# A change to a kernel

A Trainium2 kernel in raw Bass. Each change is traced through the code before it is run; then its result is given, and at the end why.

## The inputs

The reference program's inputs, by name, type and shape:

~~~text
x: float32 [6250, 64]
src: int32 [100000]
dst: int32 [100000]
edge_attr_32: float32 [100000, 32]
edge_type_2: int32 [100000]
L0_gnn_relation_emb: float32 [2, 64]
L0_gnn_att_w: float32 [128, 1]
L0_gnn_att_b: float32 [1]
L0_gnn_W_w: float32 [64, 64]
L0_gnn_W_b: float32 [64]
L1_gnn_ew1: float32 [160, 64]
L1_gnn_eb1: float32 [64]
L1_gnn_ew2: float32 [64, 64]
L1_gnn_eb2: float32 [64]
L1_gnn_nw1: float32 [128, 64]
L1_gnn_nb1: float32 [64]
L1_gnn_nw2: float32 [64, 64]
L1_gnn_nb2: float32 [64]
~~~

## The kernel

This version passes the check below. Parts that the changes do not touch are left out, as marked.

~~~python
import concourse.bass as bass
from concourse import mybir
from contextlib import ExitStack
# ... lines 4 to 9 stand in the diff
N = 6250
E = 100000
D = 64
A = 32
P = 128
HI = -(-N // P)
TG = 16
# ... lines 17 to 20 left out
WIN = 2 * P
NB = HI + 1
B2 = 3 * NB // 4
ST = 832
SG = ST // TG
SS = ST + TG
FULL = E // P
R = D + A + 4
KEY, DST, TYP0, TYP1 = range(D + A, R)
TT = 7
C7 = 7
# ... lines 32 to 37 stand in the diff
EPS = 1e-05
assert (EG - 1) * GE + TAIL * TG == E and HI == C7 * NC and TT * P >= ST
assert (E + (P - 1) * HI + HI) // P <= ST and EG % 2 == 1 and SG % 2 == 0
assert HI * P == 8 * EJ and FULL * P <= E and ST - FULL >= 0
def bass_gnn_two_layers(nc, x, src, dst, attr, etype, rel, att_w, att_b, WT, W_b,
                        ew1, eb1, ew2, eb2, nw1, nb1, nw2, nb2, out):
    sorted_rec = nc.dram_tensor("sorted_rec", (P * SS, R), f32, kind="Internal").ap()
    q_table = nc.dram_tensor("q_table", (HI * P, D), f32, kind="Internal").ap()
# ... lines 46 to 49 left out
    with ctx:
        def sb(name, shape, dt=f32):
            return ctx.enter_context(nc.sbuf_tensor(name, shape, dt))
        def sem(name):
            return ctx.enter_context(nc.semaphore(name))
        def sems(name, n):
            return [sem(f"{name}{k}") for k in range(n)]
        def merged(ap):
            return ap.rearrange("p a b -> p (a b)")
# ... lines 59 to 62 left out
        sort_buf = sb("sort_buf", [P, HI * 3 * D // 2])
# ... lines 64 to 69 left out
        attr_in = [sb(f"attr_in{s}", [P, TG, A]) for s in range(2)]
        rec = [sb(f"rec{s}", [P, TG, R]) for s in range(2)]
# ... lines 72 to 77 left out
        win_i = sb("win_i", [P, EG], i32)
        far = sb("far", [P, 1])
        outside = sb("outside", [P, 1])
        slow_i = sb("slow_i", [P, 1], i32)
        count = sb("count", [P, NB])
# ... lines 83 to 89 stand in the diff
        ones = sb("ones", [P, P])
        start = sb("start", [P, NB])
        in_group = [sb(f"in_group{s}", [P, NB], bf16) for s in range(2)]
        total = sb("total", [P, NB])
        tiles_i = sb("tiles_i", [P, NB], i32)
        tiles_j = sb("tiles_j", [P, NB], i32)
# ... lines 96 to 98 left out
        reset = of_sort(NB * (TG + 1)).rearrange("p (b k) -> p b k", b=NB)
        marks = of_sort(NB * (TG + 1)).rearrange("p (b k) -> p b k", b=NB)
        ranks = of_sort(NB * (TG + 1)).rearrange("p (b k) -> p b k", b=NB)
        picked = of_sort(NB * (TG)).rearrange("p (b k) -> p b k", b=NB)
        off = picked[:, 0:EG, :]
        base = sb("base", [P, NB])
# ... lines 105 to 110 left out
        t_cmp = merged(ranks)[:, 0:2 * TT * (HI - 1)].rearrange("p (t b) -> p t b", b=HI - 1)
        t_hi = sb("t_hi", [P, 2, TT])
        t_slot = sb("t_slot", [P, TT])
        t_out = sb("t_out", [P, 2, TT], i32)
        tile_hi = sb("tile_hi", [1, TT * P], i32)
        tile_slot = sb("tile_slot", [1, TT * P], i32)
        gidx = [sb(f"gidx{s}", [P, TG], i32) for s in range(2)]
# ... lines 118 to 123 stand in the diff
        both = [sb(f"both{s}", [P, TG, 2 * D]) for s in range(2)]
        zeros = sb("zeros", [P, 512], bf16)
        zero_rec = sb("zero_rec", [P, 1, R])
        acc0 = sb("acc0", [P, HI + SLOTS, 2 * D])
        junk_dve, junk_act, hi_h = (merged(acc0[:, 8 * n:8 * n + 4, :]).bitcast(bf16)[:, 0:EJ] for n in range(3))
        xs = sb("xs", [P, HI, D])
        att = sb("att", [P, 2, HI])
        xw = sb("xw", [P, HI])
# ... lines 132 to 147 left out
        ptab = sb("ptab", [P, HI, D])
        acc1 = sb("acc1", [P, HI + 3 * L1B, W])
        aggr = [sb(f"aggr{s}", [P, C7, W]) for s in range(2)]
        part = [hot_all[:, 0, r * C7 * D:(r + 1) * C7 * D].rearrange("p (h d) -> p h d", d=D) for r in range(2)]
        th = [merged(both[s][:, 0:4, :])[:, 0:C7 * D].rearrange("p (h d) -> p h d", d=D) for s in range(2)]
        tmp = merged(both[0][:, 4:8, :])[:, 0:C7 * D].rearrange("p (h d) -> p h d", d=D)
        mean = sb("mean", [P, C7])
# ... lines 155 to 160 stand in the diff
        attrT = [acc0[:, 8 * s:8 * s + 4, :] for s in range(2)]
        hrow = [merged(acc0[:, 16 + 10 * s:16 + 10 * s + 9, :])[:, 0:TG * W].rearrange("p (t w) -> p t w", w=W) for s in range(2)]
        hotT = acc0[:, 36:52, :]
        q_out = merged(acc0[:, 0:25, :])[:, 0:HI * D].rearrange("p (h d) -> p h d", d=D)
        hidT, nT = ([hot_all[0:W, n, 8 * P * s:8 * P * s + C7 * P] for s in range(2)] for n in range(2))
        psum = ctx.enter_context(nc.psum_tensor("psum", [P, 8, 512], f32))
        banks = psum[:, :, :].rearrange("p b n -> p (b n)")
# ... lines 168 to 173 stand in the diff
        memset_done = sem("memset_done")
        tail_zeroed = sem("tail_zeroed")
        zeroed = sem("zeroed")
# ... lines 177 to 196 left out
        att_ready = sem("att_ready")
        srec0_in = sems("srec0_in", 2)
        hot0_ready = sem("hot0_ready")
# ... lines 200 to 205 stand in the diff
        n_T1c = sem("n_T1c")
        n_lin = sem("n_lin")
        n_th = sem("n_th")
# ... lines 209 to 215 left out
        n_q = sem("n_q")
        q_stored = sem("q_stored")
        srec1_in = sems("srec1_in", 2)
        idx1_ready = sem("idx1_ready")
        rows1_in = sems("rows1_in", 2)
        hot1_ready = sem("hot1_ready")
        attr_packed = sem("attr_packed")
        attrT_done = sem("attrT_done")
        attrT_copied = sem("attrT_copied")
        hotT_done = sem("hotT_done")
        hotT_copied = sem("hotT_copied")
        pre_done = sem("pre_done")
        pre_added = sem("pre_added")
# ... lines 229 to 231 left out
        ones_set = sem("ones_set")
# ... lines 233 to 246 left out
        at = {}
        block = ctx.enter_context(nc.Block())
        def zero_last_tiles(eng, start, stop, done):
            eng.wait_ge(prep, at["ends"])
            eng.wait_ge(tail_zeroed, 16)
            ends = [eng.alloc_register(f"end{k}") for k in range(C7)]
            with eng.Fori(start, stop) as i:
                eng.load(ends, ends_i[0:1, bass.ts(i, C7)])
                for k in range(C7):
                    end = eng.snap(ends[k], min_val=0, max_val=ST - 1)
                    eng.dma_start(by_tile[:, bass.ds(end, 1), :], zero_rec[:, :, :]).then_inc(done, 16)
        @block.vector
        def _(dve):
            def chain(semaphore, start=0):
                n = [0]
                def step(ins):
                    n[0] += 1
                    ins.then_inc(semaphore, 1)
                    dve.wait_ge(semaphore, start + n[0])
                return step, n
# ... lines 267 to 318 left out
            def rank(g, s, n_slot):
# ... lines 320 to 337 left out
                if n_slot is not None:
                    dve.wait_ge(scattered[s], 16 * TG * n_slot)
                dve.scalar_tensor_tensor(place[s][:, :], pos_j[:, :], float(SS), pos_k[:, :], ALU.mult, ALU.add).then_inc(place_ready, 1)
# ... lines 341 to 348 left out
            def split_window(g, s, n_slot):
# ... lines 350 to 354 left out
                dve.wait_ge(xwin_in[s], 16 * (1 if n_slot is None else n_slot + 1))
                hi, mid, lo = (xpart[s][:, k, :, :] for k in range(3))
# ... lines 357 to 361 left out
            def indices(g, s, n_slot):
                if n_slot is not None:
                    dve.wait_ge(x_gathered[s], 16 * TG * n_slot)
                dve.tensor_copy(gidx[s][:, :], meta[:, bass.ts(g, TG), 1]).then_inc(xidx_ready, 1)
            def places(fast):
                def group(g, s, n_slot):
# ... lines 368 to 379 left out
            slow = dve.value_load(slow_i[0:1, 0:1], min_val=0, max_val=P)
# ... lines 381 to 386 left out
            dve.wait_ge(memset_done, MEMSETS)
# ... lines 388 to 405 left out
            dve.memset(acc0[:, :, :], 0.0).then_inc(added0, 1)
# ... lines 407 to 413 left out
            def edges0(g, s, n_slot, first):
                dve.wait_ge(srec0_in[s], 16 * n_slot)
                if not first:
                    dve.wait_ge(sums0, g - 1)
                hot_matrix(s, rec[s][:, :, KEY]).then_inc(hot0_ready, 1)
            def add0(g, s):
# ... lines 420 to 423 left out
                dve.tensor_tensor(view, banks[:, 2048 * s:2048 * s + SLOTS * 2 * D], view, ALU.add).then_inc(added0, 1)
# ... lines 425 to 427 left out
            with dve.Fori(1, SG // 2) as i:
                for s in range(2):
                    edges0(2 * i + s, s, i + 1, False)
# ... lines 431 to 436 stand in the diff
                nstep(dve.tensor_tensor(target, rows, mean[:, :].unsqueeze(2).to_broadcast([P, C7, D]), ALU.subtract))
                nstep(dve.tensor_tensor(tmp[:, :, :], target, target, ALU.mult))
                nstep(dve.tensor_reduce(var[b][:, :], tmp[:, :, :], AX.X, ALU.add))
                nstep(dve.tensor_scalar(var[b][:, :], var[b][:, :], 1.0 / D, EPS, ALU.mult, ALU.add))
            def scale(target, b):
# ... lines 442 to 447 stand in the diff
                    dve.wait_ge(n_th, c + 1)
                    step(dve.tensor_tensor(rows, rows, xs[:, chunks[c], :], ALU.add))
                    centre(step, rows, x1[:, chunks[c], 0:D], c % 2)
                    at["var", c] = n[0]
                if 1 <= c <= NC:
# ... lines 453 to 470 stand in the diff
                        dve.wait_ge(h_ready, 4 * g + q - 7)
                    dve.tensor_tensor(pre[s][:, 4 * q:4 * q + 4, :],
                                      psum[:, 6 + q % 2, 0:4 * D].rearrange("p (t d) -> p t d", d=D),
                                      qrow[s][:, 4 * q:4 * q + 4, :], ALU.add).then_inc(pre_added, 1)
            def add1(g):
                h0 = dve.value_load(tile_hi[0:1, bass.ds(g * TG, 1)], min_val=0, max_val=HI - 1)
                dve.wait_ge(sums1, g + 1)
# ... lines 478 to 497 stand in the diff
                    dve.wait_ge(f_out, c - 1)
                dve.tensor_tensor(hidT[c % 2][0:D, :].rearrange("p (b n) -> p b n", b=2), psum[0:D, 4:6, 0:CW // 2],
                                  x1T[0:D, c * CW:(c + 1) * CW].rearrange("p (b n) -> p b n", b=2), ALU.add).then_inc(f_sum, 1)
            step, n = chain(f_step)
            dve.wait_ge(sums1, SG)
            add_nodes(0)
            for c in range(NC + 1):
                if c + 1 < NC:
                    add_nodes(c + 1)
                if c < NC:
                    rows = th[0][:, :, :]
# ... lines 509 to 513 left out
                if c >= 1:
                    dve.wait_ge(f_rstd, c)
                    scale(xs[:, chunks[c - 1], :], (c - 1) % 2).then_inc(f_ready, 1)
        @block.sync
        def _(sp):
            sp.wait_ge(memset_done, 3)
            for a, t, done in ((src, src_i, src_loaded), (dst, dst_i, loaded), (etype, typ_i, loaded)):
                full = a[0:(EG - 1) * GE].rearrange("(g p k) -> p g k", p=P, k=TG)
                sp.dma_start(t[:, 0:EG - 1, :], full).then_inc(done, 16)
                sp.dma_start(t[0:TAIL, EG - 1, :], a[(EG - 1) * GE:E].rearrange("(p k) -> p k", k=TG)).then_inc(done, 16)
# ... lines 524 to 526 left out
            sp.dma_start(xs[:, 0:HI - 1, :], x[0:last, :].rearrange("(h p) d -> p h d", p=P)).then_inc(node_in, 16)
            sp.dma_start(xs[0:N - last, HI - 1, :], x[last:N, :]).then_inc(node_in, 16)
            sp.dma_start(attw_b[:, :, :], att_w.rearrange("(h d) o -> o h d", h=2).to_broadcast([P, 2, D])).then_inc(node_in, 16)
            sp.dma_start(attb_b[:, :], att_b.unsqueeze(0).to_broadcast([P, 1])).then_inc(node_in, 16)
            sp.dma_start(rel_b[:, :, :], rel.unsqueeze(0).to_broadcast([P, 2, D])).then_inc(node_in, 16)
# ... lines 532 to 537 left out
            for q in range(4):
                sp.dma_start(ec_blk[A * q:A * (q + 1), q, :], ew1[2 * D:2 * D + A, :]).then_inc(node_in, 16)
            attr_v = attr.rearrange("e a -> (e a)")
            def load_attr(g, s):
                sp.dma_start(merged(attr_in[s][:, :, :]),
                             attr_v[bass.ts(g, GE * A)].rearrange("(p n) -> p n", p=P)).then_inc(attr_loaded[s], 16)
            def load_window(g, s):
                first = sp.value_load(win_i[0:1, bass.ds(g, 1)], min_val=0, max_val=N - WIN)
                sp.dma_start(xwin[s][:, :, :], x[bass.ds(first, WIN), :].rearrange("(w p) d -> p w d", p=P)).then_inc(xwin_in[s], 16)
            for s in range(2):
                load_attr(s, s)
            sp.wait_ge(prep, at["windows"])
# ... lines 550 to 552 left out
            def loads(fast):
# ... lines 554 to 561 left out
                sp.dma_start(merged(attr_in[0][0:TAIL, :, :]),
                             attr_v[(EG - 1) * GE * A:E * A].rearrange("(p n) -> p n", p=TAIL)).then_inc(attr_loaded[0], 16)
# ... lines 564 to 566 left out
            sp.wait_ge(prep, at["slow"])
            slow = sp.value_load(slow_i[0:1, 0:1], min_val=0, max_val=P)
# ... lines 569 to 572 left out
            sp.wait_ge(prep, at["table"])
# ... lines 574 to 580 left out
            def load_sorted0(g, s):
                sp.dma_start(merged(rec[s][:, :, :]), by_lane[:, bass.ts(g, TG * R)]).then_inc(srec0_in[s], 16)
            def load_sorted1(g, s):
                sp.dma_start(srec1[s], by_tile[:, bass.ts(g, TG), D:R]).then_inc(srec1_in[s], 16)
            for s in range(2):
                load_sorted0(s, s)
            with sp.Fori(1, SG // 2) as i:
# ... lines 588 to 597 stand in the diff
                sp.dma_start(q_table.rearrange("(h p) d -> p h d", p=P)[:, c * C7:(c + 1) * C7, :],
                             q_out[:, c * C7:(c + 1) * C7, :]).then_inc(q_stored, 16)
            with sp.Fori(1, SG // 2) as i:
                for s in range(2):
                    sp.wait_ge(hot1_ready, 2 * i + s - 1)
                    sp.wait_ge(attr_packed, 2 * i + s - 1)
                    load_sorted1(2 * i + s, s)
            for c in range(NC):
                sp.wait_ge(f_ready, c + 1)
                rows = min(C7 * P, N - c * C7 * P)
                full = rows // P
                o = out[c * C7 * P:c * C7 * P + full * P, :].rearrange("(h p) d -> p h d", p=P)
                sp.dma_start(o, xs[:, c * C7:c * C7 + full, :]).then_inc(stored, 16)
                if rows % P:
                    sp.dma_start(out[N - rows % P:N, :], xs[0:rows % P, HI - 1, :]).then_inc(stored, 16)
            sp.wait_ge(stored, 16 * (NC + 1))
        @block.gpsimd
        def _(pool):
            pool.memset(src_i[:, EG - 1, :], HI * P).then_inc(memset_done, 1)
            pool.memset(dst_i[:, EG - 1, :], N - 1).then_inc(memset_done, 1)
            pool.memset(typ_i[:, EG - 1, :], 0).then_inc(memset_done, 1)
            pool.memset(zero_rec[:, :, :], 0.0).then_inc(memset_done, 1)
            pool.iota(iota_b[:, :], [[1, NB]], base=0, channel_multiplier=0,
                      allow_small_or_imprecise_dtypes=True).then_inc(memset_done, 1)
# ... lines 622 to 628 stand in the diff
            pool.memset(zeros[:, :], 0.0).then_inc(memset_done, 1)
            pool.memset(ec_blk[:, :, :], 0.0).then_inc(memset_done, 1)
            pool.memset(power[:, :], -0.5).then_inc(memset_done, 1)
            pool.memset(Eab[:, :], 0.0).then_inc(memset_done, 1)
            pool.memset(xs[:, HI - 1, :], 0.0).then_inc(memset_done, 1)
            pool.wait_ge(memset_done, 15)
            pool.memset(reset[:, :, 0:1], 0.0).then_inc(memset_done, 1)
            pool.memset(first_row[0:1, :], 1.0).then_inc(memset_done, 1)
            pool.affine_select(out=lower[:, :], in_=ones[:, :], compare_op=ALU.is_gt, fill=0.0, base=0,
                               pattern=[[1, P]], channel_multiplier=-1).then_inc(memset_done, 1)
            pool.affine_select(out=not_lower[:, :], in_=ones[:, :], compare_op=ALU.is_ge, fill=0.0, base=0,
                               pattern=[[-1, P]], channel_multiplier=1).then_inc(memset_done, 1)
            pool.affine_select(out=ident[:, :], in_=ones[:, :], compare_op=ALU.is_equal, fill=0.0, base=0,
# ... lines 642 to 653 stand in the diff
            def scatter(s):
                for k in range(TG):
                    pool.indirect_dma_start(
                        out=sorted_rec, out_offset=bass.IndirectOffsetOnAxis(ap=place[s][:, k:k + 1], axis=0),
                        in_=rec[s][:, k, :], in_offset=None).then_inc(scattered[s], 16)
            def scatters(fast):
                pool.reg_mov(group, 0)
                pool.reg_mov(used, 0)
                pool.reg_mov(landed, 0)
                def one(s, first=False):
                    pool.reg_add(group, group, 1)
                    if not fast:
                        pool.wait_ge(zeroed, 16)
                        pool.wait_ge(xidx_ready, group)
                        if not first:
                            pool.wait_ge(scattered[s], used)
# ... lines 670 to 673 left out
                    pool.wait_ge(rec_ready, group)
                    pool.wait_ge(place_ready, group)
# ... lines 676 to 691 left out
            pool.wait_ge(zeroed, 16 * 5 * C7)
            pool.wait_ge(zeroed_pool, 16 * (HI - 5 * C7))
            pool.wait_ge(prep, at["slow"])
            slow = pool.value_load(slow_i[0:1, 0:1], min_val=0, max_val=P)
# ... lines 696 to 699 left out
            def types0(g, s, n_slot, first):
                pool.wait_ge(srec0_in[s], 16 * n_slot)
# ... lines 702 to 712 left out
            def roots(c, ready, count, used, done):
                pool.wait_ge(ready, count)
                if c >= 2:
                    pool.wait_ge(used, c - 1)
                pool.tensor_tensor(rstd[c % 2][:, :], var[c % 2][:, :], power[:, :], ALU.pow).then_inc(done, 1)
            pool.wait_ge(att_ready, 1)
            pool.wait_ge(added0, SG + 1)
            for c in range(NC + 3):
                if c < NC:
                    hs = slice(c * C7, (c + 1) * C7)
                    for r in range(2):
                        if c >= 1:
                            pool.wait_ge(n_agg, c)
                        pool.tensor_tensor(part[r][:, :, :], acc0[:, hs, r * D:(r + 1) * D],
                                           att[:, r, hs].unsqueeze(2).to_broadcast([P, C7, D]), ALU.mult).then_inc(agg_step, 1)
                    pool.wait_ge(agg_step, 2 * c + 2)
                    if c >= 2:
                        pool.wait_ge(n_T1, c - 1)
                    pool.tensor_tensor(aggr[c % 2][:, :, 0:D], part[0][:, :, :], part[1][:, :, :], ALU.add).then_inc(n_agg, 1)
                if c >= 3:
# ... lines 733 to 751 stand in the diff
        def _(act):
            act.wait_ge(memset_done, 4)
            act.wait_ge(src_loaded, 32)
            act.dma_start(by_tile[:, FULL:SS, :], zero_rec[:, :, :].to_broadcast([P, SS - FULL, R])).then_inc(tail_zeroed, 16)
            act.wait_ge(prep, at["hi"])
            for k, b in enumerate(range(B2, NB)):
# ... lines 758 to 762 left out
            def make_rec(g, s, n_slot, fast):
                act.wait_ge(attr_loaded[s], 16 * (1 if n_slot is None else n_slot + 1))
                if n_slot is not None:
                    act.wait_ge(scattered[s], 16 * TG * n_slot)
# ... lines 767 to 779 left out
            act.wait_ge(prep, max(at["slow"], at["meta"]))
            slow = act.value_load(slow_i[0:1, 0:1], min_val=0, max_val=P)
            with act.If(slow == 0):
                records(True)
            with act.Else():
                records(False)
            act.wait_ge(att_step, at["att"])
# ... lines 787 to 792 stand in the diff
                    if c >= 2:
                        act.wait_ge(n_lin, c - 1)
                    act.activation(nT[c % 2], pair(0)[0:W], ACT.Copy).then_inc(n_T1c, 1)
                if 0 <= c - 1 < NC:
                    k = c - 1
                    act.wait_ge(n_lin, k + 1)
                    if k >= 2:
                        act.wait_ge(n_step, at["var", k - 2])
                    act.activation(th[k % 2][:, :, :], psum[:, 6 + k % 2, 0:C7 * D].rearrange("p (h d) -> p h d", d=D), ACT.Tanh).then_inc(n_th, 1)
                if 0 <= c - 2 < NC:
                    k = c - 2
                    act.wait_ge(n_T2, k + 1)
                    act.activation(x1T[:, k * CW:(k + 1) * CW], pair(2)[0:W], ACT.Copy).then_inc(n_T2c, 1)
                if 0 <= c - 3 < NC:
                    k = c - 3
                    act.wait_ge(n_pq, k + 1)
                    act.activation(ptab[:, k * C7:(k + 1) * C7, :], pair(4).rearrange("p (h w) -> p h w", w=2 * D)[:, :, 0:D], ACT.Copy).then_inc(n_p, 1)
            act.wait_ge(w_step, 1)
            act.activation(ew2T[:, :], psum[0:D, 4, 0:W], ACT.Copy).then_inc(w_copied, 1)
            act.wait_ge(w_step, 2)
            act.activation(M65[:, :], psum[0:W, 5, 0:D], ACT.Copy).then_inc(w_copied, 1)
            for c in range(NC):
                act.wait_ge(x_lin, c + 1)
# ... lines 816 to 821 stand in the diff
                act.wait_ge(srec1_in[s], 16 * n_slot)
# ... lines 823 to 833 stand in the diff
                    act.activation(hotT[:, 4 * q:4 * q + 4, :], psum[:, 3 + q % 2, :].rearrange("p (t e) -> p t e", e=P), ACT.Copy).then_inc(hotT_copied, 1)
                for q in range(4):
                    act.wait_ge(pre_added, 4 * g + q + 1)
                    if not first and q == 0:
                        act.wait_ge(sums1, g - 1)
                    act.activation(hrow[s][:, 4 * q:4 * q + 4, 0:D], pre[s][:, 4 * q:4 * q + 4, :], ACT.Relu).then_inc(h_ready, 1)
# ... lines 840 to 844 left out
            act.wait_ge(sums1, SG)
            for s in range(2):
                act.activation(hidT[s][D:W, :], x1T[D:W, 0:CW], ACT.Copy).then_inc(ones_set, 1)
            for c in range(NC + 1):
                if c < NC:
# ... lines 850 to 852 left out
                    act.activation(nT[c % 2], pair(0)[0:W], ACT.Copy).then_inc(f_Tc, 1)
# ... lines 854 to 858 left out
        def _(pe):
            pe.wait_ge(memset_done, MEMSETS)
            pe.wait_ge(prep, at["count"])
            pe.matmul(psum[:, 0, 64:64 + NB], ones[:, :], count[:, :], start=True, stop=True).then_inc(sums_ready, 1)
            pe.wait_ge(prep, at["dst"])
            pe.matmul(psum[:, 1, 0:EG], first_row[:, :],
                      meta[:, :, 1].rearrange("p (g k) -> p g k", k=TG)[:, :, 0], start=True, stop=True).then_inc(sums_ready, 1)
            pe.wait_ge(prep, at["outside"])
            pe.matmul(psum[:, 2, 0:1], ones[:, :], outside[:, :], start=True, stop=True).then_inc(sums_ready, 1)
# ... lines 868 to 874 left out
            def prefix(g, s, first=False):
# ... lines 876 to 878 left out
                pe.matmul(psum[:, 2, 0:NB], lower[:, :], in_group[s][:, :], start=first, stop=True, skip_group_check=True).then_inc(prefix_done, 1)
# ... lines 880 to 890 left out
            def unsorted(fast):
                def group(g, s, n_slot, first=False, last=False):
# ... lines 893 to 905 left out
            pe.wait_ge(prep, at["slow"])
            slow = pe.value_load(slow_i[0:1, 0:1], min_val=0, max_val=P)
# ... lines 908 to 916 left out
            def sums_of_group0(g, s, first):
# ... lines 918 to 924 left out
                for k in range(TG):
                    ins = pe.matmul(banks[:, 2048 * s:2048 * s + 2048][:, bass.ts(slots[k], 2 * D)], hot[s][:, k, :], both[s][:, k, :],
                                    start=False, stop=True, skip_group_check=True)
# ... lines 928 to 930 left out
                sums_of_group0(s, s, True)
            with pe.Fori(1, SG // 2) as i:
                for s in range(2):
# ... lines 934 to 939 stand in the diff
                    if c >= 1:
                        pe.wait_ge(n_T1c, c)
                    for h in range(C7):
                        ins = pe.transpose(banks[0:W, h * P:(h + 1) * P], aggr[c % 2][:, h, :], ident[:, :])
                    ins.then_inc(n_T1, 1)
                if 0 <= c - 3 < NC:
                    k = c - 3
                    pe.wait_ge(n_T2c, k + 1)
                    if k >= 1:
                        pe.wait_ge(n_p, k)
                        pe.wait_ge(n_q, k)
# ... lines 951 to 969 left out
            pe.wait_ge(n_q, NC)
            pe.wait_ge(n_p, NC)
            pe.transpose(psum[0:D, 4, 0:W], ew2_65[:, :], ident[0:W, 0:W]).then_inc(w_step, 1)
            pe.wait_ge(w_copied, 1)
            pe.matmul(psum[0:W, 5, 0:D], ew2T[:, :], nb64[:, :], start=True, stop=True).then_inc(w_step, 1)
            for c in range(NC):
                if c >= 2:
                    pe.wait_ge(x_linc, c - 1)
                for b in range(2):
                    ins = pe.matmul(psum[0:D, 2 * (c % 2) + b, 0:CW // 2], na65[:, :],
                                    x1T[:, c * CW + b * CW // 2:c * CW + (b + 1) * CW // 2], start=True, stop=True)
                ins.then_inc(x_lin, 1)
# ... lines 982 to 999 stand in the diff
                        pe.wait_ge(hotT_copied, 4 * g + q - 1)
                    for k in range(4):
                        ins = pe.transpose(psum[:, 3 + q % 2, k * P:(k + 1) * P], hot[s][:, 4 * q + k, :], ident[:, :])
                    ins.then_inc(hotT_done, 1)
                def values(q):
                    if q == 0:
                        pe.wait_ge(attrT_copied, g + 1)
                    if not (first and s == 0 and q < 2):
                        pe.wait_ge(pre_added, 4 * g + q - 1)
                    bank = psum[:, 6 + q % 2, 0:4 * D]
                    pe.matmul(bank, attrT[s][:, q, :], merged(ec_blk[:, :, :]), start=True, stop=False, skip_group_check=True)
                    pe.wait_ge(hotT_copied, 4 * g + q + 1)
# ... lines 1012 to 1020 stand in the diff
                transpose_hot(3)
                values(2)
                values(3)
                if not (first and s == 0):
                    pe.wait_ge(added1, g + 1)
                for b in range(3):
                    pe.matmul(psum[:, b, :], zeros[:, 0:P], zeros[:, :], start=True, stop=False, skip_group_check=True)
                for k in range(TG):
                    if k % 4 == 0:
                        pe.wait_ge(h_ready, 4 * g + k // 4 + 1)
# ... lines 1031 to 1042 stand in the diff
            def transpose_sums(c):
                if c >= 1:
                    pe.wait_ge(f_Tc, c)
                for h in range(C7):
                    ins = pe.transpose(banks[0:W, h * P:(h + 1) * P], acc1[:, c * C7 + h, :], ident[:, :])
                ins.then_inc(f_T, 1)
            transpose_sums(0)
            for c in range(NC + 1):
                if c + 1 < NC:
                    transpose_sums(c + 1)
                if c < NC:
# ... lines 1054 to 1056 left out
                    for b in range(2):
                        ins = pe.matmul(psum[0:D, 4 + b, 0:H], M65[:, :], nT[c % 2][:, b * H:(b + 1) * H], start=True, stop=True)
                    ins.then_inc(f_hid, 1)
                if c >= 1:
                    k = c - 1
                    pe.wait_ge(f_hidc, k + 1)
                    if k >= 2:
                        pe.wait_ge(f_step, at["out", k - 2])
# ... lines 1065 to 1071 stand in the diff
def kernel(**inputs):
    import numpy as np
    import concourse.bacc as bacc
# ... lines 1075 to 1086 left out
~~~

## The check

Each version is built for the chip and then run in the instruction-level simulator with its race detector on. The run must end, and the outputs must be finite and agree with the reference within bounds. A version can fail by a data race, a semaphore race, a deadlock, NaN or inf, wrong values, a read of memory that it has not written, or a refusal by the build. The simulator fills memory that was never written with NaN and refuses most reads of bytes that still belong to an earlier tile.

## Change 1, to the kernel above

~~~diff
--- before.py
+++ after.py
@@ -4,6 +4,7 @@
 f32 = mybir.dt.float32
 i32 = mybir.dt.int32
 bf16 = mybir.dt.bfloat16
+f16 = mybir.dt.float16
 ALU = mybir.AluOpType
 ACT = mybir.ActivationFunctionType
 AX = mybir.AxisListType
@@ -32,6 +33,9 @@
 NC = HI // C7
 W = D + 1
 SLOTS = TG
+NQ = 3
+QT = SG * NQ
+QW = 6
 L1B = 7
 RANK_STEPS = 10
 SPLIT_STEPS = 4
@@ -83,7 +87,7 @@
         signs = sb("signs", [P, NB])
         half_b = sb("half_b", [P, NB])
         iota_b = sb("iota_b", [P, NB])
-        iota_w = sb("iota_w", [P, 2])
+        iota_w = sb("iota_w", [P, QW])
         lower = sb("lower", [P, P], bf16)
         not_lower = sb("not_lower", [P, P], bf16)
         first_row = sb("first_row", [P, P])
@@ -118,6 +122,7 @@
         iota_lo = sb("iota_lo", [P, P])
         ident = sb("ident", [P, P])
         ident_h = sb("ident_h", [P, P], bf16)
+        ident_16 = sb("ident_16", [P, P], f16)
         hot_all = sb("hot_all", [P, 2, TG * P])
         hot = [hot_all[:, s, :].rearrange("p (t e) -> p t e", e=P) for s in range(2)]
         win_hot = [hot_all[:, s, :].bitcast(bf16).rearrange("p (w e) -> p w e", w=2) for s in range(2)]
@@ -155,6 +160,16 @@
         var = [sb(f"var{s}", [P, C7]) for s in range(2)]
         power = sb("power", [P, C7])
         rstd = [sb(f"rstd{s}", [P, C7]) for s in range(2)]
+        q_dst, q_key, q_first, q_off, q_i, q_k = (picked.rearrange("p b k -> p (b k)")[:, 0:QT] if n == 0 else
+                                                  merged((reset, marks, ranks)[(n - 1) // 2])[:, ((n - 1) % 2) * QT:((n - 1) % 2 + 1) * QT]
+                                                  for n in range(6))
+        q_i, q_k = q_i.bitcast(i32), q_k.bitcast(i32)
+        q_block = sb("q_block", [P, QT], i32)
+        q_rel = sb("q_rel", [P, QT], f16)
+        slow_q = sb("slow_q", [P, 1], i32)
+        qpart = sort_buf[:, :].bitcast(bf16).rearrange("p (h c d) -> p h c d", c=3, d=D)
+        qrest = merged(attr_in[0][:, :, :])[:, 0:C7 * D].rearrange("p (h d) -> p h d", d=D)
+        q_hot = merged(acc0[:, 52:61, :]).bitcast(bf16).rearrange("p (w e) -> p w e", w=QW)
         srec1 = [merged(rec[s][:, :, :])[:, 0:TG * (A + 4)].rearrange("p (t r) -> p t r", r=A + 4) for s in range(2)]
         qrow = [merged(both[s][:, 0:8, :]).rearrange("p (t d) -> p t d", d=D) for s in range(2)]
         pre = [merged(both[s][:, 8:16, :]).rearrange("p (t d) -> p t d", d=D) for s in range(2)]
@@ -168,6 +183,7 @@
         win_T = banks[:, 0:GE // 2].bitcast(bf16)
         CW = C7 * P
         pair = lambda b: banks[:, 512 * b:512 * b + CW]
+        relT = psum[:, 5, 0:NQ * P // 2].bitcast(f16)
         src_loaded = sem("src_loaded")
         loaded = sem("loaded")
         node_in = sem("node_in")
@@ -200,6 +216,12 @@
         both0_ready = sem("both0_ready")
         sums0 = sem("sums0")
         added0 = sem("added0")
+        q_seen = sem("q_seen")
+        q_sums = sem("q_sums")
+        q_step = sem("q_step")
+        part_step = sem("part_step")
+        relT_done = sem("relT_done")
+        q_hot_ready = sem("q_hot_ready")
         agg_step = sem("agg_step")
         n_agg = sem("n_agg")
         n_T1 = sem("n_T1")
@@ -431,6 +453,24 @@
                     add0(2 * i + s - 2, s)
             for s in range(2):
                 add0(SG - 2 + s, s)
+            step, n = chain(q_step)
+            dve.wait_ge(q_sums, 1)
+            step(dve.tensor_scalar(q_i, psum[:, 7, 0:QT], float((HI - QW) * P), None, ALU.min))
+            step(dve.tensor_scalar(q_block[:, :], q_i, 7, None, ALU.logical_shift_right))
+            step(dve.tensor_scalar(q_k, q_block[:, :], 7, None, ALU.logical_shift_left))
+            step(dve.tensor_copy(q_first, q_k))
+            step(dve.tensor_tensor(q_off, q_dst, q_first, ALU.subtract))
+            step(dve.tensor_copy(q_rel[:, :], q_off))
+            step(dve.tensor_scalar(q_off, q_off, -(QW * P - 1) / 2, None, ALU.add))
+            step(dve.tensor_tensor(q_off, q_off, q_off, ALU.mult))
+            step(dve.tensor_scalar(q_key, q_key, 1.0, None, ALU.min))
+            step(dve.tensor_tensor(q_off, q_off, q_key, ALU.mult))
+            step(dve.tensor_reduce(far[:, :], q_off, AX.X, ALU.max))
+            step(dve.tensor_scalar(outside[:, :], far[:, :], float((QW * P // 2) ** 2), None, ALU.is_ge))
+            at["q_outside"] = n[0]
+            dve.wait_ge(q_sums, 2)
+            step(dve.tensor_copy(slow_q[:, :], psum[:, 7, 0:1]))
+            at["q_slow"] = n[0]
             def centre(nstep, rows, target, b):
                 nstep(dve.tensor_reduce(mean[:, :], rows, AX.X, ALU.add))
                 nstep(dve.tensor_scalar(mean[:, :], mean[:, :], 1.0 / D, None, ALU.mult))
@@ -442,6 +482,7 @@
                 return dve.tensor_tensor(target, target, rstd[b][:, :].unsqueeze(2).to_broadcast([P, C7, D]), ALU.mult)
             step, n = chain(n_step)
             chunks = [slice(c * C7, (c + 1) * C7) for c in range(NC)]
+            pstep, pn = chain(part_step)
             for c in range(NC + 2):
                 if c < NC:
                     rows = th[c % 2][:, :, :]
@@ -453,18 +494,35 @@
                     dve.wait_ge(n_rstd, c)
                     scale(x1[:, chunks[c - 1], 0:D], (c - 1) % 2).then_inc(n_x1, 1)
                 if c >= 2:
+                    rows = q_out[:, chunks[c - 2], :]
                     dve.wait_ge(n_p, c - 1)
-                    dve.tensor_copy(q_out[:, chunks[c - 2], :], pair(4).rearrange("p (h w) -> p h w", w=2 * D)[:, :, D:2 * D]).then_inc(n_q, 1)
-            def edges1(g, s, n_slot, first):
+                    dve.tensor_copy(rows, pair(4).rearrange("p (h w) -> p h w", w=2 * D)[:, :, D:2 * D]).then_inc(n_q, 1)
+                    hi, mid, lo = (qpart[:, chunks[c - 2], k, :] for k in range(3))
+                    dve.wait_ge(n_q, c - 1)
+                    pstep(dve.tensor_copy(hi, rows))
+                    pstep(dve.tensor_tensor(qrest, rows, hi, ALU.subtract))
+                    pstep(dve.tensor_copy(mid, qrest))
+                    pstep(dve.tensor_tensor(lo, qrest, mid, ALU.subtract))
+            for s in range(2):
+                pstep(dve.memset(qrow[s][:, TG - NQ:TG, :], 0.0))
+            at["parts"] = pn[0]
+            def edges1(g, s, n_slot, first, tiles):
                 dve.wait_ge(srec1_in[s], 16 * n_slot)
                 if not first:
-                    dve.wait_ge(rows1_in[s], 16 * TG * (n_slot - 1))
+                    dve.wait_ge(rows1_in[s], 16 * tiles * (n_slot - 1))
                 dve.tensor_copy(gidx[s][:, :], srec1[s][:, :, DST - D]).then_inc(idx1_ready, 1)
                 if not first:
                     dve.wait_ge(sums1, g - 1)
                 hot_matrix(s, srec1[s][:, :, KEY - D]).then_inc(hot1_ready, 1)
-            def add_q(g, s, n_slot, first):
-                dve.wait_ge(rows1_in[s], 16 * TG * n_slot)
+            def window_matrices1(g, first=False):
+                dve.wait_ge(relT_done, g + 1)
+                if not first:
+                    dve.wait_ge(pre_done, 4 * g)
+                for w in range(QW):
+                    ins = dve.tensor_scalar(q_hot[:, w, :], relT, iota_w[:, w:w + 1], None, ALU.is_equal)
+                ins.then_inc(q_hot_ready, 1)
+            def add_q(g, s, n_slot, first, tiles):
+                dve.wait_ge(rows1_in[s], 16 * tiles * n_slot)
                 for q in range(4):
                     dve.wait_ge(pre_done, 4 * g + q + 1)
                     if not first:
@@ -478,20 +536,35 @@
                 dve.wait_ge(added1, g + 1)
                 view = merged(acc1[:, :, :])[:, bass.ds(h0 * W, 3 * L1B * W)].rearrange("p (b n) -> p b n", b=3)
                 dve.tensor_tensor(view, psum[:, 0:3, 0:L1B * W], view, ALU.add).then_inc(added1, 1)
-            for s in range(2):
-                edges1(s, s, 1, True)
-            for s in range(2):
-                add_q(s, s, 1, True)
-                add1(s)
-                edges1(2 + s, s, 2, False)
-            with dve.Fori(2, SG // 2) as i:
+            def layer1(mixed):
+                tiles = TG - NQ if mixed else TG
                 for s in range(2):
-                    add_q(2 * i + s - 2, s, i, False)
-                    add1(2 * i + s - 2)
-                    edges1(2 * i + s, s, i + 1, False)
-            for s in range(2):
-                add_q(SG - 2 + s, s, SG // 2, False)
-                add1(SG - 2 + s)
+                    edges1(s, s, 1, True, tiles)
+                if mixed:
+                    window_matrices1(0, True)
+                for s in range(2):
+                    add_q(s, s, 1, True, tiles)
+                    add1(s)
+                    if mixed:
+                        window_matrices1(s + 1)
+                    edges1(2 + s, s, 2, False, tiles)
+                with dve.Fori(2, SG // 2) as i:
+                    for s in range(2):
+                        add_q(2 * i + s - 2, s, i, False, tiles)
+                        add1(2 * i + s - 2)
+                        if mixed:
+                            window_matrices1(2 * i + s - 1)
+                        edges1(2 * i + s, s, i + 1, False, tiles)
+                for s in range(2):
+                    add_q(SG - 2 + s, s, SG // 2, False, tiles)
+                    add1(SG - 2 + s)
+                    if mixed and s == 0:
+                        window_matrices1(SG - 1)
+            slow = dve.value_load(slow_q[0:1, 0:1], min_val=0, max_val=P)
+            with dve.If(slow == 0):
+                layer1(True)
+            with dve.Else():
+                layer1(False)
             def add_nodes(c):
                 dve.wait_ge(f_hid, c + 1)
                 if c >= 2:
@@ -588,10 +661,12 @@
                 for s in range(2):
                     sp.wait_ge(both0_ready, 2 * i + s - 1)
                     sp.wait_ge(hot0_ready, 2 * i + s - 1)
+                    sp.wait_ge(q_seen, 2 * i + s - 1)
                     load_sorted0(2 * i + s, s)
             for s in range(2):
                 sp.wait_ge(both0_ready, SG - 1 + s)
                 sp.wait_ge(hot0_ready, SG - 1 + s)
+                sp.wait_ge(q_seen, SG - 1 + s)
                 load_sorted1(s, s)
             for c in range(NC):
                 sp.wait_ge(n_q, c + 1)
@@ -622,7 +697,7 @@
             pool.memset(ones[:, :], 1.0).then_inc(memset_done, 1)
             pool.iota(iota_lo[:, :], [[1, P]], base=1, channel_multiplier=0,
                       allow_small_or_imprecise_dtypes=True).then_inc(memset_done, 1)
-            pool.iota(iota_w[:, :], [[P, 2]], base=0, channel_multiplier=1,
+            pool.iota(iota_w[:, :], [[P, QW]], base=0, channel_multiplier=1,
                       allow_small_or_imprecise_dtypes=True).then_inc(memset_done, 1)
             pool.memset(reset[:, :, :], 1.0).then_inc(memset_done, 1)
             pool.memset(first_row[:, :], 0.0).then_inc(memset_done, 1)
@@ -642,12 +717,14 @@
                                pattern=[[1, P]], channel_multiplier=-1).then_inc(memset_done, 1)
             pool.affine_select(out=ident_h[:, :], in_=ones[:, :], compare_op=ALU.is_equal, fill=0.0, base=0,
                                pattern=[[1, P]], channel_multiplier=-1).then_inc(memset_done, 1)
+            pool.affine_select(out=ident_16[:, :], in_=ones[:, :], compare_op=ALU.is_equal, fill=0.0, base=0,
+                               pattern=[[1, P]], channel_multiplier=-1).then_inc(memset_done, 1)
             pool.iota(t_i[:, 0, :], [[1, TT]], base=0, channel_multiplier=TT).then_inc(memset_done, 1)
             group = pool.alloc_register("group")
             used = pool.alloc_register("used")
             landed = pool.alloc_register("landed")
-            def gather(table, rows, index, done):
-                for k in range(TG):
+            def gather(table, rows, index, done, tiles=TG):
+                for k in range(tiles):
                     pool.indirect_dma_start(
                         out=rows[:, k, 0:D], out_offset=None, in_=table,
                         in_offset=bass.IndirectOffsetOnAxis(ap=index[:, k:k + 1], axis=0)).then_inc(done, 16)
@@ -733,19 +810,25 @@
                     roots(c - 3, n_step, at["var", c - 3], n_x1, n_rstd)
             pool.wait_ge(q_stored, 16 * NC)
             pool.wait_ge(sums0, SG)
-            for s in range(2):
-                pool.wait_ge(idx1_ready, s + 1)
-                gather(q_table, qrow[s], gidx[s], rows1_in[s])
-            pool.reg_mov(group, 2)
-            pool.reg_mov(used, 0)
-            with pool.Fori(1, SG // 2) as i:
+            def rows_of_q(tiles):
                 for s in range(2):
-                    pool.reg_add(group, group, 1)
-                    pool.reg_add(used, used, 4)
-                    pool.wait_ge(q_stored, 16 * NC)
-                    pool.wait_ge(idx1_ready, group)
-                    pool.wait_ge(pre_added, used)
-                    gather(q_table, qrow[s], gidx[s], rows1_in[s])
+                    pool.wait_ge(idx1_ready, s + 1)
+                    gather(q_table, qrow[s], gidx[s], rows1_in[s], tiles)
+                pool.reg_mov(group, 2)
+                pool.reg_mov(used, 0)
+                with pool.Fori(1, SG // 2) as i:
+                    for s in range(2):
+                        pool.reg_add(group, group, 1)
+                        pool.reg_add(used, used, 4)
+                        pool.wait_ge(q_stored, 16 * NC)
+                        pool.wait_ge(idx1_ready, group)
+                        pool.wait_ge(pre_added, used)
+                        gather(q_table, qrow[s], gidx[s], rows1_in[s], tiles)
+            slow = pool.value_load(slow_q[0:1, 0:1], min_val=0, max_val=P)
+            with pool.If(slow == 0):
+                rows_of_q(TG - NQ)
+            with pool.Else():
+                rows_of_q(TG)
             for c in range(NC):
                 roots(c, f_step, at["var1", c], f_ready, f_rstd)
         @block.scalar
@@ -787,6 +870,15 @@
             for r in range(2):
                 ins = act.activation(att[:, r, :], xw[:, :], ACT.Sigmoid, bias=relw[:, r:r + 1])
             ins.then_inc(att_ready, 1)
+            def see(g, s, n_slot):
+                act.wait_ge(srec0_in[s], 16 * n_slot)
+                act.activation(q_dst[:, bass.ts(g, NQ)], rec[s][:, TG - NQ:TG, DST], ACT.Copy)
+                act.activation(q_key[:, bass.ts(g, NQ)], rec[s][:, TG - NQ:TG, KEY], ACT.Copy).then_inc(q_seen, 1)
+            for s in range(2):
+                see(s, s, 1)
+            with act.Fori(1, SG // 2) as i:
+                for s in range(2):
+                    see(2 * i + s, s, i + 1)
             for c in range(NC + 3):
                 if c < NC:
                     act.wait_ge(n_T1, c + 1)
@@ -816,6 +908,7 @@
                 act.activation(x1T[0:D, c * CW:(c + 1) * CW].rearrange("p (b n) -> p b n", b=2),
                                psum[0:D, 2 * (c % 2):2 * (c % 2) + 2, 0:CW // 2], ACT.Copy).then_inc(x_linc, 1)
             act.wait_ge(q_stored, 16 * NC)
+            act.wait_ge(part_step, at["parts"])
             for s in range(2):
                 act.activation(hrow[s][:, :, D:W], ones[:, 0:TG].unsqueeze(2), ACT.Copy).then_inc(ones_set, 1)
             def edge_group(g, s, n_slot, first):
@@ -823,11 +916,12 @@
                 if not first:
                     act.wait_ge(attrT_done, g - 1)
                 act.activation(attr_in[s][:, :, :], srec1[s][:, :, 0:A], ACT.Copy).then_inc(attr_packed, 1)
-                act.wait_ge(attrT_done, g + 1)
-                if not first:
-                    act.wait_ge(pre_done, 4 * (g - 1))
-                act.activation(attrT[s], psum[:, 5, :].rearrange("p (q e) -> p q e", e=P), ACT.Copy).then_inc(attrT_copied, 1)
                 for q in range(4):
+                    if q == 2:
+                        act.wait_ge(attrT_done, g + 1)
+                        if not first:
+                            act.wait_ge(pre_done, 4 * (g - 1))
+                        act.activation(attrT[s], psum[:, 5, :].rearrange("p (q e) -> p q e", e=P), ACT.Copy).then_inc(attrT_copied, 1)
                     act.wait_ge(hotT_done, 4 * g + q + 1)
                     if not (first and s == 0):
                         act.wait_ge(pre_done, 4 * g + q - 3)
@@ -934,6 +1028,11 @@
                     sums_of_group0(2 * i + s, s, False)
             pe.wait_ge(node_in, 16 * 21)
             pe.wait_ge(added0, SG + 1)
+            pe.wait_ge(q_seen, SG)
+            pe.matmul(psum[:, 7, 0:QT], first_row[:, :], q_dst, start=True, stop=True).then_inc(q_sums, 1)
+            pe.wait_ge(q_step, at["q_outside"])
+            pe.matmul(psum[:, 7, 0:1], ones[:, :], outside[:, :], start=True, stop=True).then_inc(q_sums, 1)
+            pe.wait_ge(q_step, at["q_slow"])
             for c in range(NC + 3):
                 if c < NC:
                     pe.wait_ge(n_agg, c + 1)
@@ -982,18 +1081,28 @@
             pe.wait_ge(x_linc, NC)
             pe.wait_ge(w_copied, 2)
             ptab_w = merged(ptab[:, :, :])
+            qpart_w = sort_buf[:, :].bitcast(bf16)
             def slot_at(v):
                 return v * W + (v // L1B) * (512 - L1B * W)
-            def edge_group(g, s, n_slot, first):
+            def edge_group(g, s, n_slot, first, mixed):
                 slots = load_tiles(slot_regs, tile_slot, g, SLOTS - 1)
                 his = load_tiles(hi_regs, tile_hi, g, HI - 1)
-                pe.wait_ge(attr_packed, g + 1)
                 if not (first and s == 0):
                     pe.wait_ge(attrT_copied, g)
-                packed = merged(attr_in[s][:, :, :])
-                for q in range(4):
-                    ins = pe.transpose(psum[:, 5, q * P:(q + 1) * P], packed[:, 4 * A * q:4 * A * (q + 1)], ident[:, :])
-                ins.then_inc(attrT_done, 1)
+                if mixed:
+                    pe.load(block_regs, q_block[0:1, bass.ts(g, NQ)])
+                    blocks = [pe.snap(r, min_val=0, max_val=HI - QW) for r in block_regs]
+                    for j in range(NQ):
+                        ins = pe.transpose(relT[:, j * P:(j + 1) * P], q_rel[:, bass.ds(g * NQ + j, 1)].to_broadcast([P, P]), ident_16[:, :])
+                    ins.then_inc(relT_done, 1)
+                def transpose_attributes():
+                    pe.wait_ge(attr_packed, g + 1)
+                    if mixed:
+                        pe.wait_ge(q_hot_ready, g + 1)
+                    packed = merged(attr_in[s][:, :, :])
+                    for q in range(4):
+                        ins = pe.transpose(psum[:, 5, q * P:(q + 1) * P], packed[:, 4 * A * q:4 * A * (q + 1)], ident[:, :])
+                    ins.then_inc(attrT_done, 1)
                 pe.wait_ge(hot1_ready, g + 1)
                 def transpose_hot(q):
                     if not (first and s == 0 and q < 2):
@@ -1012,9 +1121,18 @@
                     for k in range(4):
                         ins = pe.matmul(bank[:, k * D:(k + 1) * D], hotT[:, 4 * q + k, :],
                                         ptab_w[:, bass.ts(his[4 * q + k], D)], start=False, stop=True, skip_group_check=True)
+                    if mixed and q == 3:
+                        for j in range(NQ):
+                            k = 4 - NQ + j
+                            for n in range(3 * QW):
+                                w, part = n // 3, n % 3
+                                ins = pe.matmul(bank[:, k * D:(k + 1) * D], q_hot[:, w, j * P:(j + 1) * P],
+                                                qpart_w[:, (3 * w + part) * D:][:, bass.ds(blocks[j] * (3 * D), D)],
+                                                start=False, stop=True, skip_group_check=True)
                     ins.then_inc(pre_done, 1)
                 transpose_hot(0)
                 transpose_hot(1)
+                transpose_attributes()
                 values(0)
                 transpose_hot(2)
                 values(1)
@@ -1031,12 +1149,20 @@
                     ins = pe.matmul(banks[:, bass.ds(slot_at(slots[k]), W)], hot[s][:, k, :], hrow[s][:, k, :],
                                     start=False, stop=True, skip_group_check=True)
                 ins.then_inc(sums1, 1)
+            def layer1(mixed):
+                for s in range(2):
+                    edge_group(s, s, 1, True, mixed)
+                with pe.Fori(1, SG // 2) as i:
+                    for s in range(2):
+                        edge_group(2 * i + s, s, i + 1, False, mixed)
             pe.wait_ge(ones_set, 2)
-            for s in range(2):
-                edge_group(s, s, 1, True)
-            with pe.Fori(1, SG // 2) as i:
-                for s in range(2):
-                    edge_group(2 * i + s, s, i + 1, False)
+            pe.wait_ge(part_step, at["parts"])
+            block_regs = [pe.alloc_register(f"block{j}") for j in range(NQ)]
+            slow = pe.value_load(slow_q[0:1, 0:1], min_val=0, max_val=P)
+            with pe.If(slow == 0):
+                layer1(True)
+            with pe.Else():
+                layer1(False)
             pe.wait_ge(ones_set, 4)
             pe.wait_ge(added1, SG + 1)
             H = CW // 2
@@ -1065,7 +1191,7 @@
                     for h in range(C7):
                         ins = pe.matmul(psum[:, 6 + k % 2, h * D:(h + 1) * D], hidT[k % 2][:, h * P:(h + 1) * P], nw2_65[:, :], start=True, stop=True)
                     ins.then_inc(f_out, 1)
-MEMSETS = 22
+MEMSETS = 23
 _INS = ["x", "src", "dst", "edge_attr_32", "edge_type_2", "L0_gnn_relation_emb", "L0_gnn_att_w", "L0_gnn_att_b",
         "L0_gnn_W_wT", "L0_gnn_W_b", "L1_gnn_ew1", "L1_gnn_eb1", "L1_gnn_ew2", "L1_gnn_eb2", "L1_gnn_nw1",
         "L1_gnn_nb1", "L1_gnn_nw2", "L1_gnn_nb2"]
~~~

### Trace

1. The diff, in order.
 - Header: `f16`, `NQ = 3`, `QT = SG * NQ` = 52·3 = 156, `QW = 6`.
 - SBUF: `iota_w` grows to 6 columns. `ident_16`, `q_block`, `q_rel` and `slow_q` are new. Six `q_*` views and `qpart` lie in the sort buffer, `qrest` in `attr_in[0]`, `q_hot` in `acc0[52:61]`.
 - PSUM: `relT` is bank 5, f16; bank 7 carries two small matmuls.
 - Semaphores: `q_seen`, `q_sums`, `q_step`, `part_step`, `relT_done`, `q_hot_ready`.
 - Vector: window test, bf16 parts, `window_matrices1`, branched `layer1`.
 - Sync: three-way wait before reusing `rec`. Pool: one more select, gathers of 13 or 16 tiles, branch.
 - Scalar: `see`, later attribute copy. Tensor: the two matmuls, `relT` transposes, 54 extra matmuls per group, branch. `MEMSETS` becomes 23.

2. Sort-buffer views. `q_dst` takes 156 of the 800 columns of `picked`. `q_key` and `q_first` take reset[0:156] and [156:312], `q_off` and `q_i` the same in `marks`, `q_k` ranks[0:156]; each of those holds 850. No view overlaps another. The scalar engine writes `q_dst` only after `srec0_in`. The sync queue loads those records after waiting on `prep, at["table"]`, with the scatter waits in left-out lines. Old sort data is therefore past use as far as the printed lines show.

3. Are `rec` reads protected? `see` waits `srec0_in[s] >= 16 * n_slot`, copies tiles 13..15 of DST and KEY, and increments `q_seen` on the second copy. ScalarE's queue is strict FIFO. For i=1, s=0, sync waits `q_seen >= 1` before loading group 2; for i=25, s=1 it waits 50 before group 51. `load_sorted1(0,0)` waits 51 and `load_sorted1(1,1)` waits 52. Only one load per slot is outstanding, so `srec0_in` cannot be met by a different load.

4. The test chain. PE waits `added0 >= 53` and `q_seen >= 52`, then writes bank 7, whose previous reader was `add0`. Vector waits `q_sums >= 1`. `q_i` is capped at 43·128 = 5504, so `q_block` is at most 43, matching `max_val=HI - QW`. Each step waits for its predecessor. Relative values 0..767 give at most 383.5² after centring, and 768 or -1 gives 384.5², against the limit 384²: the boundary is exact. `q_key` capped at 1 masks padded records. The second bank 7 matmul waits for `q_outside`, after `q_i` has been read; PE then waits for `q_slow`.

5. Is f16 exact enough? 0..767 are exact. A padded record can give 0 - 5504, still finite and matching no window value. No NaN arises there, and its edge key is 0.

6. Parts. `qpart` covers 49·3·64 bf16 = 4704 fp32, the whole sort buffer, overwriting all `q_*` views. Could one still be live? `q_dst`, `q_key` and `q_off` end in the finished q chain; `q_block`, `q_rel` and `slow_q` are separate tensors. For c=2 vector waits `n_q >= 1` after its own copy, then makes hi, rest, mid and lo, each with a wait. At c=8 it is chunk 6, completing 28 steps. Two memsets bring `at["parts"]` to 30. PE and scalar both wait for it, which protects `attr_in[0]` and the `hrow`/`attrT` areas over `q_out`.

7. Memset of `qrow[s][:, 13:16, :]` touches elements 832..1023 of `both[s]`. `tmp` occupies 512..959 of `both[0]`, an overlap. The vector chain has completed every `tmp` use before that memset, and `tmp` is next used after `sums1 >= 52`. In mixed mode the gather writes only rows 0..12, so these rows stay zero through all groups. In slow mode Pool waits `idx1_ready`, incremented after the memsets, before writing them.

8. `q_hot` is 9·128 fp32 = 2304 bf16 = 6·384. `hotT` ends at row 52, `hrow[1]` at 35; no overlap. Its `acc0` rows lie beyond the 49 aggregated blocks, and add0 is finished.

9. Bank 5, group 0: PE has waited `w_copied >= 2`, `n_q` and `n_p`, so older readers are done. It writes 384 f16 columns and increments `relT_done`. The broadcast input is f16, the identity f16 and the output f16. The Trainium skill's PSUM page states that a 2-byte transpose writes aligned pairs correctly for unit step and even runs; starts 0, 256 and 512 bytes and length 128 satisfy that. The result places every edge's value on all partitions. Vector may read a 2-byte PSUM operand, and `q_hot` is in SBUF.

10. Does the attribute transpose overwrite `relT` early? `pe.wait_ge(q_hot_ready, g + 1)` precedes it. The next group's `relT` waits `attrT_copied >= g`, after scalar read the previous attributes. For g=1 that is 1; for g=51, 51. The same-bank engines are separated as the skill's PSUM collision rule demands.

11. `q_hot` reuse: window g waits `pre_done >= 4*g`, so `values(3)` of g-1 is complete. The six writes carry one increment on the last, on a FIFO engine. Indices: prologue 0,1,2; loop i=2 gives 3,4; i=25 gives 49,50; tail gives 51. All 52 occur once.

12. Deadlock test, group 1. PE passes `attrT_copied >= 1`, signals `relT_done=2`, and finds `hot1_ready=2`. Vector, after `add1(0)`, makes window 1; PE goes on. Group 2: PE signals `relT_done=3`, then waits `hot1_ready >= 3`, supplied by `edges1(2)` right after window 1. Window 2 follows `add1(1)`, which needs `sums1 >= 2`. At the tail PE group 51 has `hot1_ready=52` from the loop and receives window 51 after `add1(50)`. No cycle.

13. Scalar order. PE does hot 0, hot 1, attributes, then `values(0)`. Scalar copies q=0 and q=1, then attributes, before waiting for hot 2. PE's `attrT_copied >= g + 1` is reachable, and hot 2 follows `values(0)`. The old scalar position would have blocked on attributes ahead of hot 0; the moved copy matches the moved transposes. `attrT[s]` is overwritten after `pre_done >= 4*(g-1)`, hence after g-2.

14. Matmul arithmetic. Extra products go to k = 1,2,3 of q=3, tiles 13..15. The part offset is `(3*w+part)*64 + block*192`; the extreme is 17·64 + 43·192 + 64 = 9408, exactly the view. Weight and data are both bf16. The accumulating range 0:256 was begun by the attribute matmul, and `pre_done` comes after the last extra product. hi+mid+lo retain far more than bf16 precision.

15. Gather counts: 13 gathers add 208, and waits use `16 * tiles * n_slot`; slow mode uses 256. All branching engines test the same `slow_q`. Pool reaches it through `q_stored`, which depends on `n_q`, which follows PE's `q_slow` wait. Scalar and sync counts are branch-independent.

16. `ident_16` follows the threshold-15 wait, and MEMSETS grows by its single increment. Added SBUF is about 1.2 KB; the total cannot be formed. PE gains three registers beside the slot and hi registers, whose capacity is not shown. Uses of `iota_w` in left-out lines are also not shown.

17. No failure follows from the printed lines. The riskiest access is the reuse of PSUM bank 5 by `relT` and attributes, closed by `q_hot_ready` one way and `attrT_copied` the other. Residual risk is build-side: registers and the dynamic broadcast f16 operand. The forecast is a pass.

Verdict before the run: it passes the check (chance of passing: 80 in 100).

### Result

The version passed the check.

## Why change 1 passed

A near version failed with a data race:

~~~text
RaceCondition: Single-core race (core 0)
WRITE(acc0) without proper synchronization with prior op READ(acc0) which is DVE instruction #1120, but this WRITE is only synchronized with DVE instructions through #1098.
Prior Instruction I-1040 : DVE TensorTensor wait:S[part_step]>=17 out=[dt.float32@aggr0_set:[[455, 128], [65, 7], [1, 64]]] in=[dt.float32@acc0_set+1792:[[8320, 128], [1, 448]], dt.bfloat16@sort_buf_set+5376:[[9408, 128], [192, 7], [1, 64]]] op=AluOpType.subtract  update:S[part_step]++1
[cut]
~~~

From that version to this one (the hunks that bear on the fault; 4 others are left out):

~~~diff
--- before.py
+++ after.py
@@ -494,18 +495,16 @@
                     scale(x1[:, chunks[c - 1], 0:D], (c - 1) % 2).then_inc(n_x1, 1)
                 if c >= 2:
+                    rows = q_out[:, chunks[c - 2], :]
                     dve.wait_ge(n_p, c - 1)
-                    dve.tensor_copy(q_out[:, chunks[c - 2], :], pair(4).rearrange("p (h w) -> p h w", w=2 * D)[:, :, D:2 * D]).then_inc(n_q, 1)
-            def split_q():
-                step, n = chain(part_step)
-                for c, hs in enumerate(chunks):
-                    rows = q_out[:, hs, :]
-                    hi, mid, lo = (qpart[:, hs, k, :] for k in range(3))
-                    step(dve.tensor_copy(hi, rows))
-                    step(dve.tensor_tensor(qrest, rows, hi, ALU.subtract))
-                    step(dve.tensor_copy(mid, qrest))
-                    step(dve.tensor_tensor(lo, qrest, mid, ALU.subtract))
-                for s in range(2):
-                    step(dve.memset(qrow[s][:, TG - NQ:TG, :], 0.0))
-                at["parts"] = n[0]
+                    dve.tensor_copy(rows, pair(4).rearrange("p (h w) -> p h w", w=2 * D)[:, :, D:2 * D]).then_inc(n_q, 1)
+                    hi, mid, lo = (qpart[:, chunks[c - 2], k, :] for k in range(3))
+                    dve.wait_ge(n_q, c - 1)
+                    pstep(dve.tensor_copy(hi, rows))
+                    pstep(dve.tensor_tensor(qrest, rows, hi, ALU.subtract))
+                    pstep(dve.tensor_copy(mid, qrest))
+                    pstep(dve.tensor_tensor(lo, qrest, mid, ALU.subtract))
+            for s in range(2):
+                pstep(dve.memset(qrow[s][:, TG - NQ:TG, :], 0.0))
+            at["parts"] = pn[0]
             def edges1(g, s, n_slot, first, tiles):
                 dve.wait_ge(srec1_in[s], 16 * n_slot)
@@ -543,5 +542,4 @@
                     edges1(s, s, 1, True, tiles)
                 if mixed:
-                    split_q()
                     window_matrices1(0, True)
                 for s in range(2):
@@ -911,4 +909,5 @@
                                psum[0:D, 2 * (c % 2):2 * (c % 2) + 2, 0:CW // 2], ACT.Copy).then_inc(x_linc, 1)
             act.wait_ge(q_stored, 16 * NC)
+            act.wait_ge(part_step, at["parts"])
             for s in range(2):
                 act.activation(hrow[s][:, :, D:W], ones[:, 0:TG].unsqueeze(2), ACT.Copy).then_inc(ones_set, 1)
~~~

The riskiest reuse is `acc0`. `q_out` covers its first 3136 floats, and the scalar engine later writes `hrow` and `attrT` over parts of it. In the near version `split_q()` ran inside `layer1`, after `edges1`, so its reads of `q_out` came late. The scalar engine waited only for `q_stored`, which shows that the copies and stores were finished, not the later splits.

The message names a DVE subtract behind `S[part_step]>=17`, reading `acc0_set+1792`, 448 floats. That is chunk 4, floats 1792 to 2239. The writer is not named; it is likely the ones copy into `hrow[0]`. That view starts at row 16, float 2048, and its first ones column is float 2112, inside the read. Chunk 4 is the first chunk that this view meets.

Here each chunk is split in the node loop, and `act.wait_ge(part_step, at["parts"])` stands before the ones copies. The count is 7·4 + 2 = 30, each step incrementing after its instruction, so every split read is finished first. The later `attrT` and `hrow` writes follow on the same engine.

The deciding rule comes from the message: a write must be synchronized with earlier reads of the same memory. A variant with the moved split but without this wait is not run.

The trace in hindsight. The forecast was right. Step 6 decided it: it counts 28 split steps plus two memsets, 30, and names the scalar wait that protects "the `hrow`/`attrT` areas over `q_out`". Step 17 ranks bank 5 as the riskiest place, while the near version's race was in `acc0`; the bank 5 guards it quotes do stand in the code. Steps 2 and 16 rested partly on left-out lines. The pass settles that the build accepts the three added PE registers and the broadcast f16 transpose operand, and that the SBUF growth fits; it does not settle the chip's behaviour.

To carry over. When a new pass reads a buffer that another engine later reuses, check that the reuse waits on the new pass's own last step and not only on the older store of the same data.
